# A change to a kernel

A Trainium2 kernel in raw Bass. Each change is traced through the code before it is run; then its result is given, and at the end why.

## The inputs

From the reference program:

~~~python
kernel_name = 'mk_dlrm_tower_d1_rec_r8_0af57e'
~~~

The reference program's inputs, by name, type and shape:

~~~text
r_bottom_mlp_out: float32 [2048, 128]
ids: int32 [2048, 27]
tbl_0: float32 [1000, 128]
tbl_1: float32 [12500, 128]
tbl_2: float32 [1250, 128]
tbl_3: float32 [125000, 128]
tbl_4: float32 [1000, 128]
tbl_5: float32 [12500, 128]
tbl_6: float32 [1250, 128]
tbl_7: float32 [1250, 128]
tbl_8: float32 [1000, 128]
tbl_9: float32 [12500, 128]
tbl_10: float32 [12500, 128]
tbl_11: float32 [12500, 128]
tbl_12: float32 [1000, 128]
tbl_13: float32 [1250, 128]
tbl_14: float32 [1000, 128]
tbl_15: float32 [1000, 128]
tbl_16: float32 [12500, 128]
tbl_17: float32 [12500, 128]
tbl_18: float32 [1250, 128]
tbl_19: float32 [12500, 128]
tbl_20: float32 [1250, 128]
tbl_21: float32 [1250, 128]
tbl_22: float32 [1250, 128]
tbl_23: float32 [1000, 128]
tbl_24: float32 [1250, 128]
tbl_25: float32 [1250, 128]
tbl_26: float32 [1000, 128]
W_top1: float32 [607, 512]
b_top1: float32 [512]
W_top2: float32 [512, 256]
b_top2: float32 [256]
W_top3: float32 [256, 1]
~~~

## The kernel

This version passes the check below.

~~~python
import concourse.bass as bass
from concourse import mybir
from contextlib import ExitStack
B = 2048
F = 27
D = 128
VOCAB = [1000, 12500, 1250, 125000, 1000, 12500, 1250, 1250, 1000, 12500, 12500, 12500, 1000, 1250,
         1000, 1000, 12500, 12500, 1250, 12500, 1250, 1250, 1250, 1000, 1250, 1250, 1000]
N1, N2 = 512, 256
PAIRS = F * (F - 1) // 2
ROWS = 125
SMALLEST = [f for f in range(F) if VOCAB[f] == 8 * ROWS]
NEXT = [f for f in range(F) if VOCAB[f] == 10 * ROWS]
HOT_TABLES = SMALLEST[:4] + NEXT[:1] + SMALLEST[4:6] + NEXT[1:2] + SMALLEST[6:]
HOT = len(HOT_TABLES)
GATHERED_TABLES = [f for f in range(F) if f not in HOT_TABLES]
GATHERED = len(GATHERED_TABLES)
ORDER = HOT_TABLES + GATHERED_TABLES
CHUNKS = [VOCAB[f] // ROWS for f in HOT_TABLES]
HALF = 128
HALVES = B // HALF
TILE = 2 * HALF
WINDOW = 4
WIDE = WINDOW * HALF
OWN = [[(0, 1)], [(2, 3), (4,)], [(5, 6), (7,)], [(8, 9)]]
PARTS = 2
MASKS = 5
SLOTS = 2
STAGES = 3
PAD = 32
PACK = 2
GRAM_ROWS = (PACK - 1) * PAD + F - 1
COLUMNS = 64
STRIPS = 128 // COLUMNS
STRIP = 16
SET = STRIPS * STRIP
SETS = HALF // SET
X_CHUNKS = 3
WEIGHT_LOADS = 6 + X_CHUNKS
SPLIT = 112
Y_COLUMNS = 32
Y_STRIPS = 128 // Y_COLUMNS
def spread(count, most):
    n = -(-count // most)
    sizes = [count // n + (i < count % n) for i in range(n)]
    return [(sum(sizes[:i]), size) for i, size in enumerate(sizes)]
GROUPS = spread(GATHERED, 4)
NG = len(GROUPS)
RING = 2 * NG
BLOCKS = [(F - X_CHUNKS - 3 * r, F - 1 - 3 * r) for r in range(-(-(F - 1) // X_CHUNKS))]
BLOCK_ROW = [sum(n for _, n in BLOCKS[:r]) for r in range(len(BLOCKS))]
X_ROWS = [sum(n for i, n in BLOCKS if i + c > 0) for c in range(X_CHUNKS)]
assert max(X_ROWS) <= 128
LAST = HALVES - 1
TILES = HALVES // 2
UNITS = TILES + 1
BANKS = 3
def used(n, b):
    return (n - b + BANKS - 1) // BANKS
LOOKUPS = [(ks, 0, m + 1) for m in range(WINDOW) for ks in OWN[m]]
FRONT = len(LOOKUPS)
AFTER = []
for h in range(LAST):
    AFTER.append([len(LOOKUPS) + i for i in range(len(OWN[h % WINDOW]))])
    LOOKUPS += [(ks, h + 1, min(WINDOW, LAST - h)) for ks in OWN[h % WINDOW]]
ENTRIES = [CHUNKS[ks[0]] * len(ks) // 2 for ks, _, _ in LOOKUPS]
def entries_to(n):
    return sum(ENTRIES[:n])
def owner(entry):
    return max(n for n in range(len(LOOKUPS)) if entries_to(n) <= entry)
def lookup_fills(n):
    return [("lookup", n, k) for k in LOOKUPS[n][0]]
FRONT_ORDER = [("lookup", 0), ("lookup", 1), ("lookup", 2), ("transpose", 0, 0), ("transpose", 0, 1), ("lookup", 3),
               ("transpose", 0, 2), ("lookup", 4), ("transpose", 0, 3), ("transpose", 0, 4), ("lookup", 5)]
assert FRONT == 6 and NG == 5
FILLS = []
for what in FRONT_ORDER:
    FILLS += lookup_fills(what[1]) if what[0] == "lookup" else [what]
FRONT_FILLS = len(FILLS)
for h in range(HALVES):
    if h > 0:
        FILLS += [("transpose", h, g) for g in range(NG)]
    if h < LAST:
        for n in AFTER[h]:
            FILLS += lookup_fills(n)
NUMBER = {what: n for n, what in enumerate(FILLS)}
def transpose_fill(h, g):
    return NUMBER["transpose", h, g]
def lookup_fill(n, k):
    return NUMBER["lookup", n, k]
def on_scalar(fill):
    what, _, which = FILLS[fill]
    return fill < FRONT_FILLS or what == "lookup" or which % 2 == 1
def unit_columns(u):
    if u < TILES - 1:
        return u % 2, 0, TILE
    return (TILES - 1) % 2, (u - TILES + 1) * HALF, HALF
def build(nc, tables, idx_d, hot_ids_d, bottom_d, w1_d, wa_d, wb_d, b1_d, w2_d, b2_d, w3_d, ident_d, rowid_d, out_d):
    fp32, i32 = mybir.dt.float32, mybir.dt.int32
    f32r = mybir.dt.float32r
    ALU = mybir.AluOpType
    ACT = mybir.ActivationFunctionType
    ctx = ExitStack()
    with ctx:
        def sb(name, shape, dt):
            return ctx.enter_context(nc.sbuf_tensor(name, shape, dt))
        def ps(name, shape):
            return ctx.enter_context(nc.psum_tensor(name, shape, fp32))
        def sem(name):
            return ctx.enter_context(nc.semaphore(name))
        idx = sb("idx", [128, HALVES, GATHERED], i32)
        rows = sb("rows", [128, 2, GATHERED * D], fp32)
        eT = sb("eT", [128, HALF, PAD], fp32)
        eH = sb("eH", [128, HOT, WIDE], fp32)
        pairs = sb("pairs", [128, (F - 1) * HALF], fp32)
        x = sb("x", [128, 2, 2, X_CHUNKS * HALF], fp32)
        bottom = sb("bottom", [128, 2, TILE], fp32)
        parts = [sb(f"parts{k}", [128, PARTS, CHUNKS[k] * D], f32r) for k in range(HOT)]
        mask = sb("mask", [128, MASKS, 2 * WIDE], f32r)
        hot_i = sb("hot_i", [128, SLOTS, 2 * WIDE], i32)
        rowid = sb("rowid", [128, 8 + 10], fp32)
        ident = sb("ident", [128, 128], fp32)
        w1 = sb("w1", [128, X_CHUNKS + 1, N1], fp32)
        w2 = sb("w2", [128, N1 // 128, N2], fp32)
        w3 = sb("w3", [128, N2 // 128, Y_COLUMNS], fp32)
        b1 = sb("b1", [128, N1 // 128], fp32)
        b2 = sb("b2", [128, N2 // 128], fp32)
        h1 = sb("h1", [128, N1 // 128, TILE], fp32)
        wb = h1[:, 0:N1 // TILE, :].rearrange("p m s -> p (m s)")
        h2 = sb("h2", [128, N2 // 128, TILE], fp32)
        y = sb("y", [128, TILE // Y_STRIPS], fp32)
        col_bank = [ps(f"col_bank{b}", [128, 512]) for b in range(BANKS)]
        gram_bank = [ps(f"gram_bank{b}", [128, STRIP // PACK, 32 * PACK]) for b in range(BANKS)]
        mlp_bank = [ps(f"mlp_bank{b}", [128, 2, TILE]) for b in range(2)]
        idx_loaded = sem("idx_loaded")
        gathered = [sem(f"gathered{s}") for s in range(RING)]
        rowid_loaded = sem("rowid_loaded")
        ident_loaded = sem("ident_loaded")
        weights_loaded = sem("weights_loaded")
        w1_summed = sem("w1_summed")
        pads_cleared = sem("pads_cleared")
        table_loaded = [sem(f"table_loaded{s}") for s in range(STAGES)]
        high_made = sem("high_made")
        low_made = sem("low_made")
        hot_ids_loaded = [sem(f"hot_ids_loaded{s}") for s in range(SLOTS)]
        masks_made = sem("masks_made")
        masks_used = sem("masks_used")
        col_full = [sem(f"col_full{b}") for b in range(BANKS)]
        col_copied = [sem(f"col_copied{b}") for b in range(BANKS)]
        hot_copied = sem("hot_copied")
        gram_full = [sem(f"gram_full{b}") for b in range(BANKS)]
        gram_copied = [sem(f"gram_copied{b}") for b in range(BANKS)]
        x_loaded = [sem(f"x_loaded{p}") for p in range(2)]
        last_x_loaded = sem("last_x_loaded")
        bottom_loaded = [sem(f"bottom_loaded{p}") for p in range(2)]
        l1_full = sem("l1_full")
        h1_made = sem("h1_made")
        l2_full = sem("l2_full")
        h2_made = sem("h2_made")
        l3_full = sem("l3_full")
        y_made = sem("y_made")
        y_stored = sem("y_stored")
        def rows_of(h, g):
            first, size = GROUPS[g]
            return rows[:, h % 2, first * D:(first + size) * D]
        def stage_of(k):
            at = (0, 8 * D, 18 * D)[k % STAGES]
            return pairs[:, at:at + CHUNKS[k] * D]
        def row_of(k, c):
            at = c if CHUNKS[k] == 8 else 8 + c
            return rowid[0:ROWS, at:at + 1]
        def gathered_count(h, g):
            n = h * NG + g
            return 16 * sum(GROUPS[k % NG][1] for k in range(n % RING, n + 1, RING))
        def transposed(h, g):
            n = transpose_fill(h, g)
            return eT[:, :, HOT + GROUPS[g][0]:HOT + GROUPS[g][0] + GROUPS[g][1]], \
                col_bank[n % BANKS][:, 0:GROUPS[g][1] * HALF].rearrange("p (f s) -> p s f", s=HALF)
        def looked_up(n, k):
            _, _, wide = LOOKUPS[n]
            first = (WINDOW - wide) * HALF if n < FRONT else 0
            return eH[:, k, first:first + wide * HALF], col_bank[lookup_fill(n, k) % BANKS][:, 0:wide * HALF]
        def pairs_of(s, t, j):
            a = s * SET + t * STRIP
            return pairs[0:F - 1, :].rearrange("p (g s) -> p g s", s=HALF)[:, :, a + j:a + STRIP:PACK]
        def gram_of(b, t, j):
            row = COLUMNS * t + PAD * j
            return gram_bank[b][row:row + F - 1, :, j * (F - 1):(j + 1) * (F - 1)].rearrange("p q g -> p g q")
        def x_block(h, r):
            (i, n), row = BLOCKS[r], BLOCK_ROW[r]
            c = max(0, 1 - i)
            return x[row:row + n, h // 2 % 2, h % 2, c * HALF:X_CHUNKS * HALF], \
                pairs[0:n, (i + c - 1) * HALF:(i + X_CHUNKS - 1) * HALF]
        def layer1_out(u, m):
            if u == TILES:
                return (*col_bank, gram_bank[1].rearrange("p q g -> p (q g)"))[m][:, 0:HALF]
            _, at, size = unit_columns(u)
            return mlp_bank[m // 2][:, m % 2, at:at + size]
        def layer2_out(u, m):
            if u == TILES:
                return gram_bank[2].rearrange("p q g -> p (q g)")[:, m * HALF:(m + 1) * HALF]
            _, at, size = unit_columns(u)
            return mlp_bank[0][:, m, at:at + size]
        def layer3_out(u):
            _, _, size = unit_columns(u)
            if u == TILES:
                return gram_bank[0].rearrange("p q g -> p (q g)")[:, 0:size // Y_STRIPS]
            return mlp_bank[1][:, 0, 0:size // Y_STRIPS]
        block = ctx.enter_context(nc.Block())
        @block.gpsimd
        def _(pool):
            pool.wait_ge(idx_loaded, 16)
            for h in range(HALVES):
                for g, (first, size) in enumerate(GROUPS):
                    before = h * NG + g - RING
                    if before >= 0:
                        n = transpose_fill(before // NG, before % NG)
                        pool.wait_ge(col_full[n % BANKS], n // BANKS + 1)
                    for i in range(size):
                        f = first + i
                        pool.indirect_dma_start(
                            out=rows_of(h, g)[:, i * D:(i + 1) * D], out_offset=None, in_=tables[GATHERED_TABLES[f]],
                            in_offset=bass.IndirectOffsetOnAxis(ap=idx[:, h, f:f + 1], axis=0),
                        ).then_inc(gathered[(h * NG + g) % RING], 16)
            for b in range(BANKS):
                pool.wait_ge(gram_copied[b], STRIPS * used(HALVES * SETS, b))
            for r in range(2, len(BLOCKS), 3):
                out, src = x_block(LAST, r)
                pool.dma_start(out, src).then_inc(last_x_loaded, 16)
        @block.sync
        def _(sp):
            def load_table(k):
                src = tables[HOT_TABLES[k]].rearrange("(p c) d -> p (c d)", c=CHUNKS[k])
                for a, b in ((0, SPLIT), (SPLIT, ROWS)):
                    sp.dma_start(stage_of(k)[a:b, :], src[a:b, :]).then_inc(table_loaded[k % STAGES], 16)
            def load_hot_ids(n):
                ks, _, wide = LOOKUPS[n]
                size = len(ks) * wide * HALF
                if n >= SLOTS:
                    sp.wait_ge(masks_made, entries_to(n - SLOTS + 1))
                src = hot_ids_d[n:n + 1, 0:size]
                sp.dma_start(hot_i[:, n % SLOTS, 0:size], src.broadcast_to([128, size])).then_inc(hot_ids_loaded[n % SLOTS], 16)
            def load_bottom(t):
                if t >= 2:
                    sp.wait_ge(l1_full, 2 * (t - 1))
                sp.dma_start(bottom[:, t % 2, :], bottom_d[:, t * TILE:(t + 1) * TILE]).then_inc(bottom_loaded[t % 2], 16)
            def load_x(h, blocks):
                for b in range(BANKS):
                    sp.wait_ge(gram_copied[b], STRIPS * used((h + 1) * SETS, b))
                for r in blocks:
                    out, src = x_block(h, r)
                    sp.dma_start(out, src).then_inc(x_loaded[h % 2], 16)
            def store_y(t):
                sp.wait_ge(y_made, UNITS if t == TILES - 1 else t + 1)
                parts_of_y = 2 if t == TILES - 1 else 1
                out = out_d[:, t * TILE:(t + 1) * TILE].rearrange("a (h c s) -> c (a h) s", h=parts_of_y, c=Y_STRIPS)
                src = y[0:128:Y_COLUMNS, :].rearrange("c (h s) -> c h s", h=parts_of_y)
                sp.dma_start(out, src).then_inc(y_stored, 16)
            sp.dma_start(idx[:, :, :].rearrange("p h f -> p (h f)"), idx_d).then_inc(idx_loaded, 16)
            load_table(0)
            load_hot_ids(0)
            sp.dma_start(rowid[:, :], rowid_d).then_inc(rowid_loaded, 16)
            load_table(1)
            load_table(2)
            load_hot_ids(1)
            sp.dma_start(ident[:, :], ident_d).then_inc(ident_loaded, 16)
            for k in range(STAGES, HOT):
                sp.wait_ge(low_made, k - STAGES + 1)
                load_table(k)
                if k in (4, 6, 8, 9):
                    load_hot_ids((k + 1) // 2)
            load_hot_ids(FRONT)
            sp.dma_start(w1[:, X_CHUNKS, :], wa_d).then_inc(weights_loaded, 16)
            sp.dma_start(wb, wb_d).then_inc(weights_loaded, 16)
            for c in range(X_CHUNKS):
                sp.dma_start(w1[0:X_ROWS[c], c, :], w1_d[0:X_ROWS[c], c * N1:(c + 1) * N1]).then_inc(weights_loaded, 16)
            sp.dma_start(w2[:, :, :], w2_d.rearrange("(c p) n -> p c n", p=128)).then_inc(weights_loaded, 16)
            sp.dma_start(w3[:, :, :].rearrange("p c m -> p (c m)"), w3_d).then_inc(weights_loaded, 16)
            sp.dma_start(b1[:, :], b1_d).then_inc(weights_loaded, 16)
            sp.dma_start(b2[:, :], b2_d).then_inc(weights_loaded, 16)
            for n in range(FRONT + 1, AFTER[1][0] + 1):
                load_hot_ids(n)
            for h in range(HALVES):
                if h % 2 == 0:
                    load_bottom(h // 2)
                    if h >= 4:
                        store_y(h // 2 - 2)
                load_x(h, range(0, len(BLOCKS), 3) if h == LAST else range(len(BLOCKS)))
                if h + 1 < LAST:
                    for n in AFTER[h + 1][1:] + (AFTER[h + 2][:1] if h + 2 < LAST else []):
                        load_hot_ids(n)
            store_y(TILES - 2)
            store_y(TILES - 1)
            sp.wait_ge(y_stored, 16 * TILES)
        @block.scalar
        def _(act):
            def make_high(k):
                act.wait_ge(table_loaded[k % STAGES], 32 * (k // STAGES) + 32)
                nc.scalar.activation(parts[k][0:ROWS, 0, :], stage_of(k)[0:ROWS, :], ACT.Copy).then_inc(high_made, 1)
            def copy_lookup(n):
                for k in LOOKUPS[n][0]:
                    fill = lookup_fill(n, k)
                    if on_scalar(fill):
                        act.wait_ge(col_full[fill % BANKS], fill // BANKS + 1)
                        out, src = looked_up(n, k)
                        nc.scalar.activation(out, src, ACT.Copy).then_inc(col_copied[fill % BANKS], 1)
            def copy_transposed(h, g):
                fill = transpose_fill(h, g)
                if on_scalar(fill):
                    act.wait_ge(col_full[fill % BANKS], fill // BANKS + 1)
                    out, src = transposed(h, g)
                    nc.scalar.activation(out, src, ACT.Copy).then_inc(col_copied[fill % BANKS], 1)
            def place_hot(h, m):
                at, first, last = (h - m - 1) % WINDOW * HALF, OWN[m][0][0], OWN[m][-1][-1] + 1
                return nc.scalar.activation(eT[:, :, first:last].rearrange("p s f -> p f s"),
                                            eH[:, first:last, at:at + HALF], ACT.Copy)
            def place_early(h):
                for b in range(BANKS):
                    act.wait_ge(gram_full[b], used(h * SETS, b))
                for m in range(WINDOW):
                    if m != (h - 1) % WINDOW:
                        place_hot(h, m)
            def place_late(h):
                for n in AFTER[h - 1]:
                    for k in LOOKUPS[n][0]:
                        fill = lookup_fill(n, k)
                        act.wait_ge(col_copied[fill % BANKS], fill // BANKS + 1)
                place_hot(h, (h - 1) % WINDOW).then_inc(hot_copied, 1)
            def copy_pairs(h):
                if h > 0:
                    act.wait_ge(x_loaded[(h - 1) % 2], 16 * len(BLOCKS) * ((h - 1) // 2 + 1))
                else:
                    act.wait_ge(low_made, HOT)
                for s in range(SETS):
                    n = h * SETS + s
                    act.wait_ge(gram_full[n % BANKS], n // BANKS + 1)
                    for j in range(PACK):
                        last = nc.scalar.activation(pairs_of(s, 1, j), gram_of(n % BANKS, 1, j), ACT.Copy)
                    last.then_inc(gram_copied[n % BANKS], 1)
            def relu1(u, b):
                _, at, size = unit_columns(u)
                act.wait_ge(l1_full, 2 * u + b + 1)
                if u == 0 and b == 0:
                    act.wait_ge(w1_summed, 1)
                for m in range(2 * b, 2 * b + 2):
                    last = nc.scalar.activation(h1[:, m, at:at + size], layer1_out(u, m), ACT.Relu, bias=b1[:, m:m + 1])
                last.then_inc(h1_made, 1)
            def relu2(u):
                _, at, size = unit_columns(u)
                act.wait_ge(l2_full, u + 1)
                for m in range(2):
                    last = nc.scalar.activation(h2[:, m, at:at + size], layer2_out(u, m), ACT.Relu, bias=b2[:, m:m + 1])
                last.then_inc(h2_made, 1)
            def copy_y(u):
                _, at, size = unit_columns(u)
                act.wait_ge(l3_full, u + 1)
                if u > 0:
                    act.wait_ge(y_stored, 16 * min(u, TILES - 1))
                nc.scalar.activation(y[:, at // Y_STRIPS:(at + size) // Y_STRIPS], layer3_out(u), ACT.Copy).then_inc(y_made, 1)
            for k in (0, 1, 2):
                make_high(k)
            copy_lookup(0)
            for k in (3, 4):
                make_high(k)
            copy_lookup(1)
            make_high(5)
            copy_lookup(2)
            copy_transposed(0, 0)
            copy_transposed(0, 1)
            for k in (6, 7):
                make_high(k)
            copy_lookup(3)
            copy_transposed(0, 2)
            make_high(8)
            copy_lookup(4)
            make_high(9)
            copy_transposed(0, 3)
            copy_transposed(0, 4)
            for m in range(WINDOW):
                for n in [n for n in range(FRONT) if LOOKUPS[n][0] in OWN[m]]:
                    if n == FRONT - 1:
                        copy_lookup(n)
                    for k in LOOKUPS[n][0]:
                        fill = lookup_fill(n, k)
                        act.wait_ge(col_copied[fill % BANKS], fill // BANKS + 1)
                last = place_hot(0, m)
            last.then_inc(hot_copied, 1)
            act.wait_ge(weights_loaded, 16 * WEIGHT_LOADS)
            copy_pairs(0)
            place_early(1)
            for n in AFTER[0]:
                copy_lookup(n)
            place_late(1)
            for h in range(1, HALVES):
                for g in range(NG):
                    copy_transposed(h, g)
                if h % 2 == 0 and h >= 4:
                    copy_y(h // 2 - 2)
                copy_pairs(h)
                if h % 2 == 0:
                    relu1(h // 2 - 1, 0)
                elif h >= 3:
                    relu2(h // 2 - 1)
                if h < LAST:
                    place_early(h + 1)
                    for n in AFTER[h]:
                        copy_lookup(n)
                    place_late(h + 1)
                if h % 2 == 0:
                    relu1(h // 2 - 1, 1)
            for b in range(BANKS):
                act.wait_ge(gram_copied[b], STRIPS * used(HALVES * SETS, b))
            for r in range(1, len(BLOCKS), 3):
                out, src = x_block(LAST, r)
                nc.scalar.dma_start(out, src).then_inc(x_loaded[LAST % 2], 16)
            copy_y(TILES - 2)
            relu1(TILES - 1, 0)
            relu1(TILES - 1, 1)
            relu2(TILES - 1)
            for m in range(N1 // 128):
                act.wait_ge(l1_full, 2 * TILES + m + 1)
                nc.scalar.activation(h1[:, m, HALF:TILE], layer1_out(TILES, m), ACT.Relu, bias=b1[:, m:m + 1])\
                    .then_inc(h1_made, 1)
            relu2(TILES)
            for u in range(TILES - 1, UNITS):
                copy_y(u)
        @block.vector
        def _(dve):
            nc.vector.memset(eT[:, :, F:PAD], 0.0).then_inc(pads_cleared, 1)
            def make_masks(n, part=slice(None)):
                ks, _, wide = LOOKUPS[n]
                size = wide * HALF
                dve.wait_ge(hot_ids_loaded[n % SLOTS], 16 * (n // SLOTS) + 16)
                for c in range(ENTRIES[n])[part]:
                    entry = entries_to(n) + c
                    if entry >= MASKS:
                        old = owner(entry - MASKS)
                        at = entry - MASKS - entries_to(old)
                        if at < ENTRIES[old] - 1:
                            dve.wait_ge(masks_used, entries_to(old) - old + at + 1)
                        else:
                            fill = lookup_fill(old, LOOKUPS[old][0][-1])
                            dve.wait_ge(col_full[fill % BANKS], fill // BANKS + 1)
                    ids = hot_i[0:ROWS, n % SLOTS, 0:len(ks) * size]
                    if len(ks) == 2:
                        last = nc.vector.tensor_scalar(mask[0:ROWS, entry % MASKS, 0:2 * size], ids, row_of(ks[0], c), None,
                                                       ALU.is_equal)
                    else:
                        for i in range(2):
                            last = nc.vector.tensor_scalar(mask[0:ROWS, entry % MASKS, i * size:(i + 1) * size], ids,
                                                           row_of(ks[0], 2 * c + i), None, ALU.is_equal)
                    last.then_inc(masks_made, 1)
                    dve.drain()
            def copy_lookup(n):
                for k in LOOKUPS[n][0]:
                    fill = lookup_fill(n, k)
                    if not on_scalar(fill):
                        dve.wait_ge(col_full[fill % BANKS], fill // BANKS + 1)
                        dve.wait_ge(hot_copied, LOOKUPS[n][1])
                        out, src = looked_up(n, k)
                        nc.vector.tensor_copy(out, src).then_inc(col_copied[fill % BANKS], 1)
            def copy_transposed(h, g):
                fill = transpose_fill(h, g)
                if not on_scalar(fill):
                    dve.wait_ge(col_full[fill % BANKS], fill // BANKS + 1)
                    out, src = transposed(h, g)
                    nc.vector.tensor_copy(out, src).then_inc(col_copied[fill % BANKS], 1)
            def copy_pairs(h):
                if h > 0:
                    dve.wait_ge(x_loaded[(h - 1) % 2], 16 * len(BLOCKS) * ((h - 1) // 2 + 1))
                for s in range(SETS):
                    n = h * SETS + s
                    dve.wait_ge(gram_full[n % BANKS], n // BANKS + 1)
                    for j in range(PACK):
                        last = nc.vector.tensor_copy(pairs_of(s, 0, j), gram_of(n % BANKS, 0, j))
                    last.then_inc(gram_copied[n % BANKS], 1)
            dve.wait_ge(rowid_loaded, 16)
            def make_low(k):
                dve.wait_ge(high_made, k + 1)
                nc.vector.tensor_tensor(parts[k][0:ROWS, 1, :], stage_of(k)[0:ROWS, :],
                                        parts[k][0:ROWS, 0, :].bitcast(fp32), ALU.subtract).then_inc(low_made, 1)
            for n in range(FRONT):
                for k in LOOKUPS[n][0]:
                    make_low(k)
                make_masks(n)
            def make_entries(first, end):
                for n in range(FRONT, len(LOOKUPS)):
                    a, b = max(first, entries_to(n)), min(end, entries_to(n + 1))
                    if a < b:
                        make_masks(n, slice(a - entries_to(n), b - entries_to(n)))
            def masks_behind_gram(h):
                n = AFTER[h][0]
                pair_used = entries_to(n + 1) + MASKS
                make_entries(entries_to(n) + MASKS, pair_used)
                copy_lookup(n)
                for single in AFTER[h][1:]:
                    make_entries(pair_used, entries_to(single + 1) + MASKS)
                    copy_lookup(single)
            make_entries(entries_to(FRONT), entries_to(FRONT) + MASKS)
            copy_pairs(0)
            masks_behind_gram(0)
            dve.wait_ge(weights_loaded, 16 * WEIGHT_LOADS)
            nc.vector.tensor_tensor(w1[:, X_CHUNKS, :], w1[:, X_CHUNKS, :], wb, ALU.add).then_inc(w1_summed, 1)
            for h in range(1, HALVES):
                for g in range(NG):
                    copy_transposed(h, g)
                copy_pairs(h)
                if h < LAST:
                    masks_behind_gram(h)
        @block.tensor
        def _(pe):
            def fill_free(fill):
                if fill >= BANKS:
                    pe.wait_ge(col_copied[fill % BANKS], fill // BANKS)
            def look_up(n):
                ks, _, wide = LOOKUPS[n]
                size, chunks = wide * HALF, CHUNKS[ks[0]]
                for k in ks:
                    fill_free(lookup_fill(n, k))
                    if n < FRONT:
                        pe.wait_ge(low_made, k + 1)
                for c in range(chunks):
                    entry = entries_to(n) + c * len(ks) // 2
                    if len(ks) == 2 or c % 2 == 0:
                        pe.wait_ge(masks_made, entry + 1)
                    for i, k in enumerate(ks):
                        fill = lookup_fill(n, k)
                        at = (i if len(ks) == 2 else c % 2) * size
                        for part in range(PARTS):
                            last = nc.tensor.matmul(
                                col_bank[fill % BANKS][:, 0:size], parts[k][0:ROWS, part, c * D:(c + 1) * D],
                                mask[0:ROWS, entry % MASKS, at:at + size], start=(c == 0 and part == 0),
                                stop=(c == chunks - 1 and part == PARTS - 1))
                        if c == chunks - 1:
                            last.then_inc(col_full[fill % BANKS], 1)
                    if c < chunks - 1 and (len(ks) == 2 or c % 2 == 1):
                        last.then_inc(masks_used, 1)
            def transpose(h, g):
                fill = transpose_fill(h, g)
                pe.wait_ge(gathered[(h * NG + g) % RING], gathered_count(h, g))
                fill_free(fill)
                for i in range(GROUPS[g][1]):
                    last = nc.tensor.transpose(col_bank[fill % BANKS][:, i * HALF:(i + 1) * HALF],
                                               rows_of(h, g)[:, i * D:(i + 1) * D], ident[:, :])
                last.then_inc(col_full[fill % BANKS], 1)
            def multiply_pairs(h):
                for fill in (transpose_fill(h, NG - 2), transpose_fill(h, NG - 1)):
                    pe.wait_ge(col_copied[fill % BANKS], fill // BANKS + 1)
                pe.wait_ge(hot_copied, h + 1)
                for s in range(SETS):
                    n = h * SETS + s
                    if n >= BANKS:
                        pe.wait_ge(gram_copied[n % BANKS], STRIPS * (n // BANKS))
                    for q in range(STRIP // PACK):
                        for t in range(STRIPS):
                            a = s * SET + t * STRIP + q * PACK
                            last = nc.tensor.matmul(
                                gram_bank[n % BANKS][COLUMNS * t:COLUMNS * t + GRAM_ROWS, q, 0:PACK * (F - 1)],
                                eT[:, a:a + PACK, :].rearrange("p s f -> p (s f)")[:, 0:GRAM_ROWS],
                                eT[:, a:a + PACK, 1:F], start=True, stop=True)
                    last.then_inc(gram_full[n % BANKS], 1)
            def layer1(u, blocks):
                buf, at, size = unit_columns(u)
                for m in blocks:
                    if m == 0:
                        for half in ((0, 1) if u < TILES - 1 else (0,)):
                            pe.wait_ge(x_loaded[half], 16 * len(BLOCKS) * (u + 1))
                        pe.wait_ge(bottom_loaded[buf], 16 * (u // 2 + 1))
                        if u > 0:
                            pe.wait_ge(h2_made, u)
                    if m == 2 and u > 0:
                        pe.wait_ge(y_made, u)
                    nc.tensor.matmul(layer1_out(u, m), w1[:, X_CHUNKS, m * 128:(m + 1) * 128], bottom[:, buf, at:at + size],
                                     start=True, stop=False)
                    for c in range(X_CHUNKS):
                        k = X_ROWS[c]
                        last = nc.tensor.matmul(layer1_out(u, m).rearrange("p (h s) -> p h s", s=HALF),
                                                w1[0:k, c, m * 128:(m + 1) * 128],
                                                x[0:k, buf, at // HALF:(at + size) // HALF, c * HALF:(c + 1) * HALF],
                                                start=False, stop=(c == X_CHUNKS - 1))
                    if m % 2 == 1:
                        last.then_inc(l1_full, 1)
            def last_layer1_bottom():
                pe.wait_ge(gram_copied[1], STRIPS * used(HALVES * SETS, 1))
                for m in range(N1 // 128):
                    nc.tensor.matmul(layer1_out(TILES, m), w1[:, X_CHUNKS, m * 128:(m + 1) * 128],
                                     bottom[:, (TILES - 1) % 2, HALF:TILE], start=True, stop=False)
            def last_layer1_pairs():
                direct = sum(1 for r in range(len(BLOCKS)) if r % 3 != 2)
                pe.wait_ge(x_loaded[LAST % 2], 16 * (len(BLOCKS) * (TILES - 1) + direct))
                pe.wait_ge(last_x_loaded, 16 * (len(BLOCKS) - direct))
                for m in range(N1 // 128):
                    for c in range(X_CHUNKS):
                        k = X_ROWS[c]
                        last = nc.tensor.matmul(layer1_out(TILES, m), w1[0:k, c, m * 128:(m + 1) * 128],
                                                x[0:k, (TILES - 1) % 2, 1, c * HALF:(c + 1) * HALF],
                                                start=False, stop=(c == X_CHUNKS - 1))
                    last.then_inc(l1_full, 1)
            def layer2(u):
                _, at, size = unit_columns(u)
                pe.wait_ge(h1_made, 2 * u + (2 if u < TILES else 4))
                for m in range(N2 // 128):
                    for c in range(N1 // 128):
                        last = nc.tensor.matmul(layer2_out(u, m), w2[:, c, m * 128:(m + 1) * 128],
                                                h1[:, c, at:at + size], start=(c == 0), stop=(c == N1 // 128 - 1))
                last.then_inc(l2_full, 1)
            def layer3(u):
                _, at, size = unit_columns(u)
                pe.wait_ge(h2_made, u + 1)
                part = size // Y_STRIPS
                for c in range(N2 // 128):
                    for t in range(Y_STRIPS):
                        last = nc.tensor.matmul(layer3_out(u)[t * Y_COLUMNS:(t + 1) * Y_COLUMNS, :], w3[:, c, :],
                                                h2[:, c, at + t * part:at + (t + 1) * part],
                                                start=(c == 0), stop=(c == N2 // 128 - 1))
                last.then_inc(l3_full, 1)
            for what, *which in FRONT_ORDER:
                if what == "lookup":
                    look_up(*which)
                else:
                    if which[1] == 0:
                        pe.wait_ge(ident_loaded, 16)
                    transpose(*which)
            pe.wait_ge(pads_cleared, 1)
            multiply_pairs(0)
            for n in AFTER[0]:
                look_up(n)
            for h in range(1, LAST):
                for g in range(NG):
                    transpose(h, g)
                if h % 2 == 0:
                    if h >= 4:
                        layer3(h // 2 - 2)
                    if h == 2:
                        pe.wait_ge(weights_loaded, 16 * WEIGHT_LOADS)
                        pe.wait_ge(w1_summed, 1)
                    layer1(h // 2 - 1, range(2))
                elif h >= 3:
                    layer2(h // 2 - 1)
                multiply_pairs(h)
                for n in AFTER[h]:
                    look_up(n)
                if h % 2 == 0:
                    layer1(h // 2 - 1, range(2, 4))
            for g in range(NG):
                transpose(LAST, g)
            layer2(TILES - 2)
            multiply_pairs(LAST)
            layer3(TILES - 2)
            layer1(TILES - 1, range(4))
            last_layer1_bottom()
            layer2(TILES - 1)
            last_layer1_pairs()
            layer2(TILES)
            layer3(TILES - 1)
            layer3(TILES)
def kernel(**inputs):
    import numpy as np
    import concourse.bacc as bacc
    from concourse.bass_utils import run_bass_kernel_spmd
    nc = bacc.Bacc("TRN2", target_bir_lowering=False, num_devices=1)
    arrays = {}
    def put(name, a):
        a = np.ascontiguousarray(a)
        arrays[name] = a
        return nc.dram_tensor(name, a.shape, mybir.dt.from_np(a.dtype), kind="ExternalInput").ap()
    ids = np.asarray(inputs["ids"])
    w_top1 = np.asarray(inputs["W_top1"])
    w1_pairs = np.zeros((max(X_ROWS), X_CHUNKS, N1), w_top1.dtype)
    for (first, n), row in zip(BLOCKS, BLOCK_ROW):
        for i in range(max(first, 1), first + X_CHUNKS):
            for j in range(i):
                a, b = max(ORDER[i], ORDER[j]), min(ORDER[i], ORDER[j])
                w1_pairs[row + j, i - first] = w_top1[D + a * (a - 1) // 2 + b]
    hot_ids = np.zeros((len(LOOKUPS), 2 * WIDE), ids.dtype)
    for n, (ks, first, wide) in enumerate(LOOKUPS):
        part = ids[first * HALF:(first + wide) * HALF, [HOT_TABLES[k] for k in ks]]
        hot_ids[n, 0:part.size] = part.T.reshape(-1)
    w_top3 = np.asarray(inputs["W_top3"])
    w3_padded = np.zeros((128, N2 // 128, Y_COLUMNS), w_top3.dtype)
    w3_padded[:, :, 0] = w_top3.reshape(N2 // 128, 128).T
    row_ids = [np.arange(128 * c, dtype=np.float32).reshape(128, c) for c in (8, 10)]
    tables = [put(f"in_tbl_{f}", inputs[f"tbl_{f}"]) for f in range(F)]
    args = [
        put("in_gather_ids", ids[:, GATHERED_TABLES].reshape(HALVES, HALF, GATHERED).transpose(1, 0, 2).reshape(HALF, -1)),
        put("in_hot_ids", hot_ids),
        put("in_bottom", np.asarray(inputs["r_bottom_mlp_out"]).T),
        put("in_w1_pairs", w1_pairs.reshape(-1, X_CHUNKS * N1)),
        put("in_w1_bottom_a", w_top1[0:D]),
        put("in_w1_bottom_b", w_top1[D + PAIRS:]),
        put("in_b1", np.asarray(inputs["b_top1"]).reshape(N1 // 128, 128).T),
        put("in_w2", inputs["W_top2"]),
        put("in_b2", np.asarray(inputs["b_top2"]).reshape(N2 // 128, 128).T),
        put("in_w3", w3_padded.reshape(128, -1)),
        put("in_identity", np.eye(128, dtype=np.float32)),
        put("in_row_of_chunk", np.concatenate(row_ids, axis=1)),
    ]
    out = nc.dram_tensor("out_y", (1, B), mybir.dt.float32, kind="ExternalOutput").ap()
    build(nc, tables, *args, out)
    r = run_bass_kernel_spmd(nc, [arrays], core_ids=[0])
    return r.results[0]["out_y"].reshape(B, 1)
~~~

## The check

Each version is built for the chip and then run in the instruction-level simulator with its race detector on. The run must end, and the outputs must be finite and agree with the reference within bounds. A version can fail by a data race, a semaphore race, a deadlock, NaN or inf, wrong values, a read of memory that it has not written, or a refusal by the build. The simulator fills memory that was never written with NaN and refuses most reads of bytes that still belong to an earlier tile.

## Change 1, to the kernel above

~~~diff
--- before.py
+++ after.py
@@ -57,7 +57,7 @@
 BANKS = 3
 def used(n, b):
     return (n - b + BANKS - 1) // BANKS
-LOOKUPS = [(ks, 0, m + 1) for m in range(WINDOW) for ks in OWN[m]]
+LOOKUPS = [(ks, 0, m + 1) for m in range(WINDOW) for ks in OWN[m] if len(ks) == 2]
 FRONT = len(LOOKUPS)
 AFTER = []
 for h in range(LAST):
@@ -70,16 +70,22 @@
     return max(n for n in range(len(LOOKUPS)) if entries_to(n) <= entry)
 def lookup_fills(n):
     return [("lookup", n, k) for k in LOOKUPS[n][0]]
-FRONT_ORDER = [("lookup", 0), ("lookup", 1), ("lookup", 2), ("transpose", 0, 0), ("transpose", 0, 1), ("lookup", 3),
-               ("transpose", 0, 2), ("lookup", 4), ("transpose", 0, 3), ("transpose", 0, 4), ("lookup", 5)]
-assert FRONT == 6 and NG == 5
+LATE = {ks[0]: m for m in range(WINDOW) for ks in OWN[m] if len(ks) == 1}
+SPLITS = [k for k in range(HOT) if k not in LATE] + list(LATE)
+EXTRA = [[k for k, m in LATE.items() if h <= m] for h in range(max(LATE.values()) + 1)]
+EXTRA_IDS = [(h, k) for h, ks in enumerate(EXTRA) for k in ks]
+def groups_of(h):
+    return range(NG + (h < len(EXTRA)))
+FRONT_ORDER = [("lookup", 0), ("lookup", 1), ("transpose", 0, 0), ("transpose", 0, 1), ("lookup", 2),
+               ("transpose", 0, 2), ("transpose", 0, 3), ("transpose", 0, 4), ("transpose", 0, 5), ("lookup", 3)]
+assert FRONT == 4 and NG == 5
 FILLS = []
 for what in FRONT_ORDER:
     FILLS += lookup_fills(what[1]) if what[0] == "lookup" else [what]
 FRONT_FILLS = len(FILLS)
 for h in range(HALVES):
     if h > 0:
-        FILLS += [("transpose", h, g) for g in range(NG)]
+        FILLS += [("transpose", h, g) for g in groups_of(h)]
     if h < LAST:
         for n in AFTER[h]:
             FILLS += lookup_fills(n)
@@ -108,7 +114,7 @@
             return ctx.enter_context(nc.psum_tensor(name, shape, fp32))
         def sem(name):
             return ctx.enter_context(nc.semaphore(name))
-        idx = sb("idx", [128, HALVES, GATHERED], i32)
+        idx = sb("idx", [128, HALVES * GATHERED + len(EXTRA_IDS)], i32)
         rows = sb("rows", [128, 2, GATHERED * D], fp32)
         eT = sb("eT", [128, HALF, PAD], fp32)
         eH = sb("eH", [128, HOT, WIDE], fp32)
@@ -132,6 +138,7 @@
         col_bank = [ps(f"col_bank{b}", [128, 512]) for b in range(BANKS)]
         gram_bank = [ps(f"gram_bank{b}", [128, STRIP // PACK, 32 * PACK]) for b in range(BANKS)]
         mlp_bank = [ps(f"mlp_bank{b}", [128, 2, TILE]) for b in range(2)]
+        extra_gathered = [sem(f"extra_gathered{h}") for h in range(len(EXTRA))]
         idx_loaded = sem("idx_loaded")
         gathered = [sem(f"gathered{s}") for s in range(RING)]
         rowid_loaded = sem("rowid_loaded")
@@ -164,8 +171,11 @@
             first, size = GROUPS[g]
             return rows[:, h % 2, first * D:(first + size) * D]
         def stage_of(k):
-            at = (0, 8 * D, 18 * D)[k % STAGES]
+            at = SPLITS.index(k) % STAGES * 8 * D
             return pairs[:, at:at + CHUNKS[k] * D]
+        def extra_row(h, k):
+            at = (h % 2 * len(LATE) + list(LATE).index(k)) * D
+            return h1[:, 2:4, :].rearrange("p m s -> p (m s)")[:, at:at + D]
         def row_of(k, c):
             at = c if CHUNKS[k] == 8 else 8 + c
             return rowid[0:ROWS, at:at + 1]
@@ -174,6 +184,11 @@
             return 16 * sum(GROUPS[k % NG][1] for k in range(n % RING, n + 1, RING))
         def transposed(h, g):
             n = transpose_fill(h, g)
+            if g == NG:
+                ks = EXTRA[h]
+                step = ks[1] - ks[0] if len(ks) == 2 else 1
+                return eT[:, :, ks[0]:ks[-1] + 1:step], \
+                    col_bank[n % BANKS][:, 0:len(ks) * HALF].rearrange("p (f s) -> p s f", s=HALF)
             return eT[:, :, HOT + GROUPS[g][0]:HOT + GROUPS[g][0] + GROUPS[g][1]], \
                 col_bank[n % BANKS][:, 0:GROUPS[g][1] * HALF].rearrange("p (f s) -> p s f", s=HALF)
         def looked_up(n, k):
@@ -220,8 +235,18 @@
                         f = first + i
                         pool.indirect_dma_start(
                             out=rows_of(h, g)[:, i * D:(i + 1) * D], out_offset=None, in_=tables[GATHERED_TABLES[f]],
-                            in_offset=bass.IndirectOffsetOnAxis(ap=idx[:, h, f:f + 1], axis=0),
+                            in_offset=bass.IndirectOffsetOnAxis(ap=idx[:, h * GATHERED + f:h * GATHERED + f + 1], axis=0),
                         ).then_inc(gathered[(h * NG + g) % RING], 16)
+                if h < len(EXTRA):
+                    if h >= 2:
+                        n = transpose_fill(h - 2, NG)
+                        pool.wait_ge(col_full[n % BANKS], n // BANKS + 1)
+                    for k in EXTRA[h]:
+                        at = HALVES * GATHERED + EXTRA_IDS.index((h, k))
+                        pool.indirect_dma_start(
+                            out=extra_row(h, k), out_offset=None, in_=tables[HOT_TABLES[k]],
+                            in_offset=bass.IndirectOffsetOnAxis(ap=idx[:, at:at + 1], axis=0),
+                        ).then_inc(extra_gathered[h], 16)
             for b in range(BANKS):
                 pool.wait_ge(gram_copied[b], STRIPS * used(HALVES * SETS, b))
             for r in range(2, len(BLOCKS), 3):
@@ -232,7 +257,7 @@
             def load_table(k):
                 src = tables[HOT_TABLES[k]].rearrange("(p c) d -> p (c d)", c=CHUNKS[k])
                 for a, b in ((0, SPLIT), (SPLIT, ROWS)):
-                    sp.dma_start(stage_of(k)[a:b, :], src[a:b, :]).then_inc(table_loaded[k % STAGES], 16)
+                    sp.dma_start(stage_of(k)[a:b, :], src[a:b, :]).then_inc(table_loaded[SPLITS.index(k) % STAGES], 16)
             def load_hot_ids(n):
                 ks, _, wide = LOOKUPS[n]
                 size = len(ks) * wide * HALF
@@ -256,19 +281,19 @@
                 out = out_d[:, t * TILE:(t + 1) * TILE].rearrange("a (h c s) -> c (a h) s", h=parts_of_y, c=Y_STRIPS)
                 src = y[0:128:Y_COLUMNS, :].rearrange("c (h s) -> c h s", h=parts_of_y)
                 sp.dma_start(out, src).then_inc(y_stored, 16)
-            sp.dma_start(idx[:, :, :].rearrange("p h f -> p (h f)"), idx_d).then_inc(idx_loaded, 16)
-            load_table(0)
+            sp.dma_start(idx[:, :], idx_d).then_inc(idx_loaded, 16)
+            load_table(SPLITS[0])
             load_hot_ids(0)
             sp.dma_start(rowid[:, :], rowid_d).then_inc(rowid_loaded, 16)
-            load_table(1)
-            load_table(2)
+            load_table(SPLITS[1])
+            load_table(SPLITS[2])
             load_hot_ids(1)
             sp.dma_start(ident[:, :], ident_d).then_inc(ident_loaded, 16)
-            for k in range(STAGES, HOT):
-                sp.wait_ge(low_made, k - STAGES + 1)
-                load_table(k)
-                if k in (4, 6, 8, 9):
-                    load_hot_ids((k + 1) // 2)
+            for i in range(STAGES, HOT):
+                sp.wait_ge(low_made, i - 1 if i == HOT - 1 else i - STAGES + 1)
+                load_table(SPLITS[i])
+                if i in (4, 6):
+                    load_hot_ids(i // 2)
             load_hot_ids(FRONT)
             sp.dma_start(w1[:, X_CHUNKS, :], wa_d).then_inc(weights_loaded, 16)
             sp.dma_start(wb, wb_d).then_inc(weights_loaded, 16)
@@ -295,7 +320,8 @@
         @block.scalar
         def _(act):
             def make_high(k):
-                act.wait_ge(table_loaded[k % STAGES], 32 * (k // STAGES) + 32)
+                i = SPLITS.index(k)
+                act.wait_ge(table_loaded[i % STAGES], 32 * (i // STAGES) + 32)
                 nc.scalar.activation(parts[k][0:ROWS, 0, :], stage_of(k)[0:ROWS, :], ACT.Copy).then_inc(high_made, 1)
             def copy_lookup(n):
                 for k in LOOKUPS[n][0]:
@@ -311,7 +337,8 @@
                     out, src = transposed(h, g)
                     nc.scalar.activation(out, src, ACT.Copy).then_inc(col_copied[fill % BANKS], 1)
             def place_hot(h, m):
-                at, first, last = (h - m - 1) % WINDOW * HALF, OWN[m][0][0], OWN[m][-1][-1] + 1
+                ks = [k for k in sum(OWN[m], ()) if h >= len(EXTRA) or k not in EXTRA[h]]
+                at, first, last = (h - m - 1) % WINDOW * HALF, ks[0], ks[-1] + 1
                 return nc.scalar.activation(eT[:, :, first:last].rearrange("p s f -> p f s"),
                                             eH[:, first:last, at:at + HALF], ACT.Copy)
             def place_early(h):
@@ -357,25 +384,21 @@
                 if u > 0:
                     act.wait_ge(y_stored, 16 * min(u, TILES - 1))
                 nc.scalar.activation(y[:, at // Y_STRIPS:(at + size) // Y_STRIPS], layer3_out(u), ACT.Copy).then_inc(y_made, 1)
-            for k in (0, 1, 2):
+            for k in SPLITS[0:3]:
                 make_high(k)
             copy_lookup(0)
-            for k in (3, 4):
+            for k in SPLITS[3:6]:
                 make_high(k)
             copy_lookup(1)
-            make_high(5)
-            copy_lookup(2)
             copy_transposed(0, 0)
             copy_transposed(0, 1)
-            for k in (6, 7):
+            for k in SPLITS[6:8]:
                 make_high(k)
-            copy_lookup(3)
-            copy_transposed(0, 2)
-            make_high(8)
-            copy_lookup(4)
-            make_high(9)
-            copy_transposed(0, 3)
-            copy_transposed(0, 4)
+            copy_lookup(2)
+            for g in (2, 3, 4, 5):
+                copy_transposed(0, g)
+            for k in LATE:
+                make_high(k)
             for m in range(WINDOW):
                 for n in [n for n in range(FRONT) if LOOKUPS[n][0] in OWN[m]]:
                     if n == FRONT - 1:
@@ -392,7 +415,7 @@
                 copy_lookup(n)
             place_late(1)
             for h in range(1, HALVES):
-                for g in range(NG):
+                for g in groups_of(h):
                     copy_transposed(h, g)
                 if h % 2 == 0 and h >= 4:
                     copy_y(h // 2 - 2)
@@ -496,13 +519,17 @@
                 for single in AFTER[h][1:]:
                     make_entries(pair_used, entries_to(single + 1) + MASKS)
                     copy_lookup(single)
-            make_entries(entries_to(FRONT), entries_to(FRONT) + MASKS)
+            for k in LATE:
+                make_low(k)
+            ahead = entries_to(FRONT) + MASKS
+            make_entries(entries_to(FRONT), ahead - 2)
             copy_pairs(0)
+            make_entries(ahead - 2, ahead)
             masks_behind_gram(0)
             dve.wait_ge(weights_loaded, 16 * WEIGHT_LOADS)
             nc.vector.tensor_tensor(w1[:, X_CHUNKS, :], w1[:, X_CHUNKS, :], wb, ALU.add).then_inc(w1_summed, 1)
             for h in range(1, HALVES):
-                for g in range(NG):
+                for g in groups_of(h):
                     copy_transposed(h, g)
                 copy_pairs(h)
                 if h < LAST:
@@ -517,8 +544,8 @@
                 size, chunks = wide * HALF, CHUNKS[ks[0]]
                 for k in ks:
                     fill_free(lookup_fill(n, k))
-                    if n < FRONT:
-                        pe.wait_ge(low_made, k + 1)
+                    if n < FRONT or k in LATE and n == AFTER[LATE[k]][1]:
+                        pe.wait_ge(low_made, SPLITS.index(k) + 1)
                 for c in range(chunks):
                     entry = entries_to(n) + c * len(ks) // 2
                     if len(ks) == 2 or c % 2 == 0:
@@ -537,14 +564,19 @@
                         last.then_inc(masks_used, 1)
             def transpose(h, g):
                 fill = transpose_fill(h, g)
-                pe.wait_ge(gathered[(h * NG + g) % RING], gathered_count(h, g))
+                if g == NG:
+                    pe.wait_ge(extra_gathered[h], 16 * len(EXTRA[h]))
+                    sources = [extra_row(h, k) for k in EXTRA[h]]
+                else:
+                    pe.wait_ge(gathered[(h * NG + g) % RING], gathered_count(h, g))
+                    sources = [rows_of(h, g)[:, i * D:(i + 1) * D] for i in range(GROUPS[g][1])]
                 fill_free(fill)
-                for i in range(GROUPS[g][1]):
-                    last = nc.tensor.transpose(col_bank[fill % BANKS][:, i * HALF:(i + 1) * HALF],
-                                               rows_of(h, g)[:, i * D:(i + 1) * D], ident[:, :])
+                for i, src in enumerate(sources):
+                    last = nc.tensor.transpose(col_bank[fill % BANKS][:, i * HALF:(i + 1) * HALF], src, ident[:, :])
                 last.then_inc(col_full[fill % BANKS], 1)
             def multiply_pairs(h):
-                for fill in (transpose_fill(h, NG - 2), transpose_fill(h, NG - 1)):
+                for g in groups_of(h)[-3:]:
+                    fill = transpose_fill(h, g)
                     pe.wait_ge(col_copied[fill % BANKS], fill // BANKS + 1)
                 pe.wait_ge(hot_copied, h + 1)
                 for s in range(SETS):
@@ -626,7 +658,7 @@
             for n in AFTER[0]:
                 look_up(n)
             for h in range(1, LAST):
-                for g in range(NG):
+                for g in groups_of(h):
                     transpose(h, g)
                 if h % 2 == 0:
                     if h >= 4:
@@ -679,10 +711,12 @@
     w_top3 = np.asarray(inputs["W_top3"])
     w3_padded = np.zeros((128, N2 // 128, Y_COLUMNS), w_top3.dtype)
     w3_padded[:, :, 0] = w_top3.reshape(N2 // 128, 128).T
+    gather_ids = ids[:, GATHERED_TABLES].reshape(HALVES, HALF, GATHERED).transpose(1, 0, 2)
+    extra_ids = [ids[h * HALF:(h + 1) * HALF, [HOT_TABLES[k]]] for h, k in EXTRA_IDS]
     row_ids = [np.arange(128 * c, dtype=np.float32).reshape(128, c) for c in (8, 10)]
     tables = [put(f"in_tbl_{f}", inputs[f"tbl_{f}"]) for f in range(F)]
     args = [
-        put("in_gather_ids", ids[:, GATHERED_TABLES].reshape(HALVES, HALF, GATHERED).transpose(1, 0, 2).reshape(HALF, -1)),
+        put("in_gather_ids", np.concatenate([gather_ids.reshape(HALF, -1)] + extra_ids, axis=1)),
         put("in_hot_ids", hot_ids),
         put("in_bottom", np.asarray(inputs["r_bottom_mlp_out"]).T),
         put("in_w1_pairs", w1_pairs.reshape(-1, X_CHUNKS * N1)),
~~~

### Trace

1. Hunks in order.
- LOOKUPS/FRONT: the front keeps only paired lookups, so FRONT goes from 6 to 4.
- LATE, SPLITS, EXTRA, EXTRA_IDS, `groups_of`, FRONT_ORDER and FILLS: a new table order, a sixth transpose group, and new fill numbers for `col_bank`.
- `idx`: becomes 2-D with five more columns.
- `extra_gathered`: new semaphores.
- `stage_of`: slots in `pairs` at 0, 8D and 16D by SPLITS index. `extra_row`: lives in `h1[:, 2:4, :]`.
- `transposed`: a strided `eT` output for group 5.
- gpsimd: extra indirect gathers.
- sync: table loads in SPLITS order, with new waits on `low_made`, and moved hot-id loads.
- scalar: `make_high` order and wait, `place_hot` range, copy order.
- vector: low parts of LATE tables after the front, split mask entries, `groups_of`.
- tensor: `low_made` waits by SPLITS index, `transpose` sources, `multiply_pairs` waits.
- host: `in_gather_ids` gets five columns.

2. Constants. Eight tables have 1000 rows and ten have 1250, so HOT is 4+1+2+1+2 = 10, with k=4 and k=7 of ten chunks. GATHERED is 17 and the groups are 4,4,3,3,3, so NG is 5. LATE = {4:1, 7:2}. SPLITS = [0,1,2,3,5,6,8,9,4,7]. EXTRA = [[4,7],[4,7],[7]], five ids. The front lookups are (0,1), (2,3), (5,6), (8,9). `assert FRONT == 4 and NG == 5` holds.

3. Fills. Lookups 0 and 1 take 0..3, T(0,0) and T(0,1) take 4 and 5, lookup 2 takes 6 and 7, T(0,2)..T(0,5) take 8..11, lookup 3 takes 12 and 13. PE issues in FRONT_ORDER and scalar copies in the same order, all with fill < 14. The bank order is consistent.

4. `idx` and host. The columns are 16*17+5 = 277; `gather_ids.reshape(HALF, -1)` gives 272 and each extra id array is [128,1]. `idx[:, h * GATHERED + f]` matches the host's (sample, half, table) layout. Shapes agree.

5. `extra_row`: do its bytes hit `wb`? `wb` is `h1[:, 0:2]`, while the extras use `h1[:, 2:4]`, 512 elements = 4 rows of D (two halves, two tables). Half 2's k=7 row reuses half 0's slot, behind `pool.wait_ge(col_full[n % BANKS], n // BANKS + 1)` on T(0,5). `relu1(0, 1)` writes `h1[:, 2:4]` only after scalar has copied T(2,5) in its own order and after the `l1_full` wait. These bytes are separate where they need to be.

6. Strided `eT`: for [4,7] the step is 3 and the slice 4:8:3 names columns 4 and 7; for [7] it is 7:8. `place_hot` drops EXTRA tables: m=1 gives 2..3 for h=0,1 and 2..4 from h=2; m=2 gives 5..6 for h=0..2. For k=4, the lookup after half 1 covers halves 2..5, so no half is uncovered.

7. Stage slots. Index 8 (k=4) sits at 16D..26D, the end of `pairs`' 26*128 columns. Index 9 (k=7) sits at 0..10D and overlaps index 7 (k=9) at 8D..16D. That is the reason for `sp.wait_ge(low_made, i - 1 if i == HOT - 1 else i - STAGES + 1)`: index 9 waits for `low_made` >= 8. Vector makes lows in the order 0,1,2,3,5,6,8,9, then 4,7, so the eighth low is k=9. The overlap is covered by that wait.

8. Does the vector's `make_low` match the new order? Its body is not in the diff: `dve.wait_ge(high_made, k + 1)`. Scalar now makes highs in SPLITS order, so the wait value k+1 no longer equals index+1. By k:
- 0..3: waits 1..4, equal to index+1.
- 5 (index 4): waits 6, one more high than needed.
- 6 (index 5): waits 7, needing high of index 6 (k=8).
- 8 (index 6): waits 9, needing high of index 8 (k=4).
- 9 (index 7): waits 10, needing all ten highs, the tenth being k=7.

9. Do the early excess waits clear? For k=5, index 5's load needs `low_made` >= 3, and scalar does `SPLITS[3:6]` after `copy_lookup(0)`; that clears. For k=6, index 6's load needs `low_made` >= 4, and scalar reaches `SPLITS[6:8]` after `copy_lookup(1)` and two transposes, none of which needs low of k=6; that clears with 7 highs, and low reaches 6. The hot-id loads on SP between them wait for `masks_made` 8 and 16, which lookups 0 and 1 provide.

10. For k=8, `high_made` >= 9 is needed. Index 7's load needs low 5 and index 8's needs low 6; both are met. Scalar passes `copy_lookup(2)` (lows of 5 and 6 are made, masks of n=2 follow them on the vector queue), then T(0,2)..T(0,5), then `for k in LATE: make_high(k)`. High of k=4 is the ninth increment. Low of k=8 runs, `low_made` = 7. Vector then goes on within lookup 3's `for k in LOOKUPS[n][0]` to k=9.

11. For k=9, vector waits for `high_made` >= 10. The tenth increment is `make_high(7)`: it waits `act.wait_ge(table_loaded[i % STAGES], 32 * (i // STAGES) + 32)` with i=9, which is `table_loaded[0]` >= 128. That semaphore gets 32 from each of indices 0, 3, 6 and 9, so it stays at 96 until SP issues index 9's load. SP stands at `sp.wait_ge(low_made, 8)` with `low_made` = 7. The eighth increment is low of k=9, the instruction vector is holding. The cycle is vector (k=9) → scalar (`make_high(7)`) → SP (load of index 9) → vector.

12. Can another increment break it? `low_made` is raised only by `make_low`, and `high_made` only by `make_high`; `for k in LATE: make_low(k)` comes later on the vector's queue. PE, at `look_up(3)`, waits `low_made` >= SPLITS.index(9)+1 = 8, so it stops too. No schedule avoids it, since each count has a fixed order.

13. Remaining places. PE's `pe.wait_ge(low_made, SPLITS.index(k) + 1)` is right for the new order. `multiply_pairs` waits on the last three groups of `groups_of(h)`, and for h=0 that includes T(0,5). The mask split `ahead - 2` only delays two entries past `copy_pairs(0)`. The excess waits in step 9 are stronger than needed, so they bring no race ahead of the stall; the too-small waits, k=4 at 5 and k=7 at 8, lie behind k=9 on the same queue.

14. Weighing: up to the stall, the staging reuse, the extra gathers and the operand slices show no earlier fault. The stale `high_made` wait of `k + 1` closes a three-engine cycle on every schedule, with ten highs demanded before the eighth low and the eighth low demanded before the tenth table load. The forecast is a deadlock.

Verdict before the run: it deadlocks (chance of passing: 3 in 100).

### Result

The version deadlocked.

~~~text
DeadlockException: Deadlock detected!
simulate(): machine quiescent with 7 timeline(s) still parked — deadlock:
  Core 0: SP waits for DVE, DVE waits for ACT, ACT waits for SP.
  Core 0: SP is stuck at I-997 (DMACopy, kernel.py:260): low_made (Sem123) is 7 and must be >= 8. DVE I-2030 (TensorTensor, kernel.py:503) would add 1, but DVE is stuck at it; 2 more instructions would add to it.
  Core 0: DVE is stuck at I-2030 (TensorTensor, kernel.py:503): high_made (Sem122) is 9 and must be >= 10. ACT I-1316 (Activation, kernel.py:325) would add 1, but ACT is stuck at it.
  Core 0: ACT is stuck at I-1316 (Activation, kernel.py:325): table_loaded0 (Sem119) is 96 and must be >= 128. SP I-997 (DMACopy, kernel.py:260) would add 16, but SP is stuck at it; 1 more instruction would add to it.
  Core 0: PE is stuck at I-3085 (EventSemaphore, just before kernel.py:557): low_made (Sem123) is 7 and must be >= 8. DVE I-2030 (TensorTensor, kernel.py:503) would add 1, but DVE is stuck at it; 2 more instructions would add to it.
  Core 0: PL is stuck at I-229 (RegisterMove, just before kernel.py:236): col_full1 (Sem129) is 4 and must be >= 6. PE I-3124 (Matmult, kernel.py:557) would add 1, but comes 32 instructions after I-3085, where PE is stuck; 38 more instructions would add to it.
~~~

## Trying a fix

Steps 8 to 11 found it: DVE's `high_made` 9 of 10, ACT's `table_loaded0` 96 of 128 and SP's `low_made` 7 of 8 form that cycle, set by `dve.wait_ge(high_made, k + 1)`. The repair counts highs by position in `SPLITS`, the order scalar makes them.

~~~diff
--- before.py
+++ after.py
@@ -500,5 +500,5 @@
             dve.wait_ge(rowid_loaded, 16)
             def make_low(k):
-                dve.wait_ge(high_made, k + 1)
+                dve.wait_ge(high_made, SPLITS.index(k) + 1)
                 nc.vector.tensor_tensor(parts[k][0:ROWS, 1, :], stage_of(k)[0:ROWS, :],
                                         parts[k][0:ROWS, 0, :].bitcast(fp32), ALU.subtract).then_inc(low_made, 1)
~~~

The low of table 9 now needs eight highs, which scalar makes before lookup 2's copies; the eighth low releases the last table load, and then the tenth high. The lows of tables 4 and 7 now wait for 9 and 10, so they no longer pass too early. The risk is a fault the stall hid, in the extra gathers, the strided copies or the reuse of `h1`; the recounted orders and slots show none. Chance of passing: 90 in 100.

The patched version passed the check.

The run confirms the patch in the simulator (the patched version was not run on a chip). It cures the fault: each low waits for its own table's high, with no surplus order, and the change stays whole. One phrase of the forecast is wrong, "so they no longer pass too early": in the failing version those two lows stood behind the low of k=9 on vector's queue and were not reached.

## Why change 1 failed

The rule comes from the code and the message: a wait must not need an increment that comes behind itself. In the passing kernel the highs ran in table order, 0..9, so `k + 1` was the right count. A chip would hang as well (not run); the Trainium skill's page on debugging hangs names unsatisfiable semaphore waits as a cause.

The trace in hindsight. The forecast was right, and by the real cause. Step 8 decided it, by finding the unchanged `k + 1` against the SPLITS order, and step 11 closed the cycle; step 12's stop of PE is in the message as well. The first result settles that the early excess waits of step 9 clear. The too-small waits of step 13 lay behind the stall and were not reached; the patched version has them at 9 and 10. Its pass also bears out, in the simulator, the staging and `extra_row` reuse of steps 5 and 7.

To carry over. When a change reorders the producers of a counting semaphore, recompute every wait whose threshold came from the old index, including those in unchanged lines on other engines, and check that none needs an increment that depends on the waiting instruction.
